# A change to a kernel

A Trainium2 kernel in raw Bass for eight cores. Each change is traced through the code before it is run; then its result is given, and at the end why.

## The inputs

From the reference program:

~~~python
kernel_name = 'mk_conv_attn_hybrid_d2_conv_nchw96_83e6d9'
~~~

The reference program's inputs, by name, type and shape, before any split over the cores:

~~~text
x: float32 [8, 96, 56, 56]
L0_conv_w_qkv: float32 [288, 96]
L0_conv_b_qkv: float32 [288]
L0_conv_w_dm: float32 [49, 64, 7, 7]
L0_conv_b_dm: float32 [49]
L0_conv_bias_table: float32 [49, 3]
L0_conv_w_proj: float32 [96, 96]
L0_conv_b_proj: float32 [96]
L1_attn_Wqkv: float32 [96, 288]
L1_attn_bqkv: float32 [288]
L1_attn_Wff: float32 [96, 96]
L1_attn_bff: float32 [96]
L1_ffn_W1: float32 [384, 96]
L1_ffn_b1: float32 [384]
L1_ffn_W2: float32 [96, 384]
L1_ffn_b2: float32 [96]
~~~

## The kernel

This version passes the check below. Parts that the changes do not touch are left out, as marked.

~~~python
import concourse.bass as bass
from concourse import mybir
from contextlib import ExitStack
F32, F32R, BF16 = mybir.dt.float32, mybir.dt.float32r, mybir.dt.bfloat16
F16, F8 = mybir.dt.float16, mybir.dt.float8e5
ALU = mybir.AluOpType
ACT = mybir.ActivationFunctionType
AX = mybir.AxisListType
CORES = 8
C, H, W = 96, 56, 56
N = H * W
NH, HD, WIN = 3, 32, 7
NO = WIN * WIN
PAD = WIN // 2
HP, WP = H + 2 * PAD, W + 2 * PAD
CA = C + 1
ROWS2 = H // 2
ROWP = HP // 2
NP = 7
TILES = 15
# ... lines 21 to 24 left out
ZERO, HALF, TWO, MTWO, ONE, MONE, INF = range(NP)
# ... lines 26 to 32 left out
KH = 2 * HD
# ... lines 34 to 38 left out
T = 4
# ... lines 40 to 42 left out
T = 4
QW = T + WIN - 1
NQ = QW * QW
NB1 = W // T
NB = NB1 * NB1
HB = NB // 2
UNITS = NH * 4
SEG, LEAD = 131, 30
NCH = 7
CP = N // NCH
CB = NB // NCH
SR = CP // W + 2 * PAD
VR = 6
# ... lines 56 to 58 left out
STRIPS = 5
PT = CP // 4
LH, LD = 6, 16
FF = 3
CHAIN = 4
NW = 16
AV = (("value_sum", 0, 0), ("windows", 0, 2), ("windows", 0, 3), ("project", 1), ("tok_split", 2),
      ("value_sum", 0, 1), ("tok_n", 2), ("residual", 1), ("windows", -1, 0), ("value_sum", 0, 2), ("tok_t", 1),
      ("value_sum", 0, 3), ("windows", -1, 1), ("gram", 2))
# ... lines 68 to 86 stand in the diff
        for k in range(NP):
            out.append(("conv", h, k, 0))
            if h or k:
                out.append(("evac", h - (k == 0), (k - 1) % NP))
            out += early.get((h, k), [])
            if h and 1 <= k < 5:
                out.append(("soft_max", 4 * h - 5 + k))
            out += mid.get((h, k), [])
            if GROUPS[k] == 2:
                out.append(("conv", h, k, 1))
            if h == 0 and k + 2 < NP:
                out.append(("w", k + 2))
            ahead = NP * h + k + 2
            if ahead < NP * NH:
                out.append(("qk", *divmod(ahead, NP)))
            if h and 1 <= k < 5:
                out.append(("soft_exp", 4 * h - 5 + k))
            if h and 2 <= k < 6:
                out.append(("probs", 4 * h - 6 + k))
            out += late.get((h, k), [])
            if h == 1 and k == 0:
                out.append(("quantise",))
            elif h and prep < 11:
                out.append(("prep", prep))
# ... lines 111 to 121 stand in the diff
            if 0 <= t < NCH:
                if what == "windows":
                    out += [("windows", t * 7 + q) for q in range(*ZSUB[m[0]]) if t * 7 + q >= 6]
                elif what == "value_sum":
                    out += [("value_sum", t * ZG + m[0])] + ONCE.get(t * ZG + m[0], [])
                else:
                    out.append((what, t, *m))
    out.append(("gram_sum",))
    out += [("chain", c) for c in range(CHAIN)]
    for k in range(NCH + 3):
        for what, behind, *m in SLOT:
            if what == "attn":
                out += [("attn", t) for t in (range(2) if k == 0 else (k + 1,)) if t < NCH]
# ... lines 135 to 138 left out
def build(nc, x_d, w_qkv, b_qkv, w_dm, b_dm, table, w_proj, b_proj, wqkv1, bqkv1, wff, bff,
          w1, b1, w2, b2, out_d):
    ctx = ExitStack()
    with ctx:
        def sb(name, shape, dt=F32):
            return ctx.enter_context(nc.sbuf_tensor(name, shape, dt))
        x_img = x_d.rearrange("b c h w -> (b c) (h w)")
        out_img = out_d.rearrange("b c h w -> (b c) (h w)")
        PS = [ctx.enter_context(nc.psum_tensor(f"bank{b}", [128, 512], F32)) for b in range(8)]
# ... lines 148 to 151 left out
        prep_ps = PS[7]
        win_ps, z_ps = (PS[2], PS[0], PS[1]), PS[6:8]
        proj_ps, tok1_ps, gram_ps = PS[5], PS[3], PS[4]
        tok_t_ps = PS[5]
        token_ps, attn_ps = (PS[3], PS[0]), (PS[6], PS[7])
        hid_ps, y_ps = (PS[5], PS[4], PS[1]), PS[2]
        ident = sb("ident", [128, 128])
        identb = sb("identb", [128, 128], BF16)
        x1 = sb("x1", [C, N])
# ... lines 161 to 174 left out
        wpt = sb("wpt", [C, C])
        ph = sb("ph", [CA, NH, C])
# ... lines 177 to 180 left out
        wqt = sb("wqt", [C, CA])
# ... lines 182 to 185 left out
        w1t = sb("w1t", [C, FF * 128], BF16)
        w2t = sb("w2t", [128, FF, C], BF16)
        b1q = sb("b1q", [128, FF]); b2q = sb("b2q", [C, 1])
        with ExitStack() as conv_ctx:
# ... lines 190 to 192 left out
            pl = conv_ctx.enter_context(nc.sbuf_tensor("pl", [128, NP, PN], F32))
            qkh, qkl = (conv_ctx.enter_context(nc.sbuf_tensor(n, [128, NP, PN], F32R)) for n in ("qkh", "qkl"))
            wch, wcl = (conv_ctx.enter_context(nc.sbuf_tensor(n, [128, 2 * NP - 1, YT * 2 * NO], F32R))
# ... lines 196 to 198 left out
        strips = [sb(f"strip{t}", [CA, NB1 * SR * QW]) for t in range(STRIPS)]
        assert 2 * VR * 4 * 128 * 2 + 2 * NB1 * SR * QW * 4 <= (6 + 4 + 2 + NP) * PN * 4
        z_sb = sb("z_sb", [CA, 2, CB * NH * T * T])
        zx = sb("zx", [128, N])
        xo = sb("xo", [C, 2, CP])
# ... lines 204 to 217 stand in the diff
        s_w1 = ws[:, 384:672].rearrange("p (m c) -> p m c", m=FF)
        s_w2 = ws[0:C, 672:1056]
        s_b1 = ws[:, 1056:1059]
        s_b2 = ws[0:C, 1059:1060]
        s_w1q = ws[:, 1064:1136].bitcast(F8).rearrange("p (m c) -> p m c", m=FF)
        s_w2q = ws[0:C, 1136:1232].bitcast(F8)
        s_b1q = ws[:, 1232:1233].bitcast(F8)[:, 0:FF]
        s_b2q = ws[0:C, 1233:1234].bitcast(F8)[:, 0:1]
        s_w1b = ws[:, 1240:1384].bitcast(BF16).rearrange("p (m c) -> p m c", m=FF)
        s_w2b = ws[0:C, 1384:1576].bitcast(BF16)
        dm_n = KH * WIN
        s_ah = ah[:, :, :].rearrange("p b n -> p (b n)").bitcast(F32)
        s_raw = s_ah[0:NO, 0:dm_n * WIN]
        s_ring = s_ah[0:NO, 0:WSLOTS * KH * (WIN + 2)].rearrange("p (k n) -> p k n", k=WSLOTS)
        s_tap = al[:, :, :].rearrange("p b n -> p (b n)").bitcast(F32)[0:NO, 0:WIN * KH * (WIN + 2)]
# ... lines 233 to 239 stand in the diff
         lt_ok mx_ok sub_ok ex_ok sm_ok rs_ok exw_ok pt_ok ah_ok al_ok
# ... lines 241 to 250 stand in the diff
         lt_ok, mx_ok, sub_ok, ex_ok, sm_ok, rs_ok, exw_ok, pt_ok, ah_ok, al_ok,
# ... lines 252 to 263 stand in the diff
            return NP * h + k
        def raw_bank(n):
            return raw_ps[n] if n < len(raw_ps) else raw_ps[0]
        def conv_bank(gg):
            return conv_ps[gg % 3][0:2 * NO, 0:MN]
        def conv_released(e, gg):
            h, k = divmod(gg, NP)
            if k in KACT:
                e.wait_ge(ev_act, len(KACT) * h + KACT.index(k) + 1)
            else:
                e.wait_ge(ev_free, len(KDVE) * h + KDVE.index(k) + 1)
        def weight(k, grp):
# ... lines 276 to 281 stand in the diff
            if k in (ZERO, INF):
                return s_tap[:, 3 if k == INF else 4 * grp, :]
            return s_ring[:, (2 * (k - HALF) + grp) % WSLOTS, :]
        def combined(k, grp):
            n = (2 * (k - HALF) + grp) % WSLOTS
            return s_ring[:, n:n + 1, KH:KH * (WIN + 1)]
        def wt_bank(k, grp):
            return wt_ps[weight(k, grp) % 2][:, 0:YT * 2 * NO]
        def diagonal(slot, vy):
            flat = exw[:, slot * 2 + vy, 0:T * (SEG + 1)]
            return flat.rearrange("p (x s) -> p x s", s=SEG + 1)[:, :, LEAD:LEAD + WIN * QW]\
                .rearrange("p x (i j) -> p x i j", j=QW)[:, :, :, 0:WIN]
        def unit(g):
            return g // 2 % 2, g // 4, g % 2
        def lt_bank(g):
            return PS[6] if g % 2 and g < UNITS - 2 else PS[3]
# ... lines 298 to 305 left out
            return lt_bank(g) if vy else pt_ps
        def probs_ps(g, vy):
            return probs_bank(g, vy)[0:NQ, 0:T * HB].rearrange("p (b x) -> p b x", x=T)
        def win_v(q):
# ... lines 310 to 315 stand in the diff
                    stages[what](*a)
        block = ctx.enter_context(nc.Block())
        @block.sync
        def _(e):
            for k in range(2):
                e.dma_start(x1[:, k * N // 2:(k + 1) * N // 2], x_img[:, k * N // 2:(k + 1) * N // 2])\
                 .then_inc(x_in[k], 16)
            for dst, src in (
                    (s_qkv, w_qkv.rearrange("(m o) c -> o m c", m=3)),
                    (wqk[C:CA, :, 0:HD], b_qkv[0:C].rearrange("(a h o) -> a h o", a=1, h=NH)),
                    (wqk[C:CA, :, HD:2 * HD], b_qkv[C:2 * C].rearrange("(a h o) -> a h o", a=1, h=NH))):
                e.dma_start(dst, src, allow_slow_non_contiguous=True).then_inc(w_qk_in, 16)
            e.dma_start(s_raw, w_dm.rearrange("o c y x -> o (c y x)")).then_inc(w_dm_in, 16)
            for dst, src in (
# ... lines 330 to 339 left out
                e.dma_start(dst, src, allow_slow_non_contiguous=True).then_inc(w_in, 16)
            def ffn_out(t):
                e.wait_ge(o_ok, t + 1)
                e.dma_start(out_img[:, t * CP:(t + 1) * CP], xo[:, t % 2, :]).then_inc(out_ok[t % 2], 16)
            run({"ffn_out": ffn_out})
            for k in range(2):
                e.wait_ge(out_ok[k], 16 * ((NCH + 1 - k) // 2))
        @block.gpsimd
        def _(e):
            made = [0]
            def const(ins):
                ins.then_inc(const_ok, 1)
                made[0] += 1
                e.wait_ge(const_ok, made[0])
# ... lines 354 to 370 left out
            const(e.memset(bass.AP(pl, INF * PN + TILES - 1, [[NP * PN, 128], [TILES, ROWP]]), 0.0))
            assert made[0] == N_CONST_QK
            const(e.memset(exw[:, :, :], 0.0))
            const(e.tensor_copy(identb[:, :], ident[:, :]))
            const(e.memset(mask[:, :], float(LD) ** -0.5))
            blocks(mask, LD)
            const(e.memset(bfr[0:C, :], 0.0))
            assert made[0] == N_CONST
            e.wait_ge(gn_var2, 1)
# ... lines 380 to 386 stand in the diff
                    e.wait_ge(qk_lo, NP * NH)
# ... lines 388 to 401 stand in the diff
                    assert made[0] == N_ALL
            def rstd(n):
                e.wait_ge(mv_ok, n + 1)
                e.tensor_scalar(trs[:, n % 2, :], tmv[:, n % 2, :, 1], 1e-5, None, ALU.add).then_inc(eps_ok, 1)
                e.wait_ge(eps_ok, n + 1)
                e.tensor_tensor(trs[:, n % 2, :], trs[:, n % 2, :], mhalf[0:PT, :], ALU.pow).then_inc(trs_ok, 1)
            def tok_split(t):
                e.wait_ge(th_ok, t + 1)
                e.tensor_tensor(thl[:, t % 2, :, 1, 0:CA], tok[:, t % 2, :, :],
                                thl[:, t % 2, :, 0, 0:CA], ALU.subtract).then_inc(tl_ok, 1)
            def ffn_out(t):
                e.wait_ge(y16b_ok, t + 1)
                if t >= 2:
                    e.wait_ge(out_ok[t % 2], 16 * (t // 2))
                e.tensor_tensor(xo[:, t % 2, :], x1[:, t * CP:(t + 1) * CP], y16, ALU.add).then_inc(o_ok, 1)
            run({"strip": strip_part, "tok_t": rstd, "tok_split": tok_split,
# ... lines 418 to 423 stand in the diff
            e.wait_ge(gn_var, 1)
            e.matmul(gn_ps[0:C, 0:1], gmat[:, :], gdv[:, 2:3], start=True, stop=True).then_inc(gn_mm, 1)
            e.wait_ge(const_ok, N_CONST_QK)
# ... lines 427 to 435 stand in the diff
                    e.wait_ge(ring_ok, 1)
                for grp in range(GROUPS[k]):
                    n = weight(k, grp)
                    if n >= 2:
                        e.wait_ge(wcl_ok, n - 1)
                    for yy in range(2 * YT):
# ... lines 442 to 455 stand in the diff
                g = 4 * h + n
                if h == 0:
                    e.wait_ge(wqk_ok, 3)
                    e.wait_ge(gn_var2, 1)
# ... lines 460 to 463 left out
                for f in range(2):
                    last = e.matmul(raw_bank(g)[64 * f:64 * f + 64, 0:(r1 - r0) * WP], wqk[:, h, :],
                                    xp_v[:, 2 * r0 + f:2 * r1:2, :], start=True, stop=True)
                last.then_inc(raw_mm, 1)
            def conv(h, k, part):
                gg = product(h, k)
                if part == 0:
                    if h == 0:
                        e.wait_ge(wcl_ok, weight(k, GROUPS[k] - 1) + 1)
# ... lines 473 to 475 left out
                for y in range(YT):
                    for term, (wt, src) in enumerate(((wch, qkh), (wch, qkl), (wcl, qkh))):
                        rhs = bass.AP(src, k * PN + y * TILES + part, [[NP * PN, 128], [TILES, 2], [2 * TILES, NB1], [1, NB1]])
                        last = e.matmul(conv_bank(gg), wt[:, weight(k, part), y * 2 * NO:(y + 1) * 2 * NO], rhs,
                                        start=(part == 0 and y == 0 and term == 0),
                                        stop=(part == GROUPS[k] - 1 and y == YT - 1 and term == 2))
                if part == GROUPS[k] - 1:
                    last.then_inc(conv_ok, 1)
            def prep(n):
                b = prep_ps
                if n == 0:
                    e.wait_ge(w_in, 16 * NW)
                    e.wait_ge(const_ok, N_CONST)
                else:
                    e.wait_ge(prep_ok, n)
                if n == 0:
                    ins = e.transpose(b[0:C, 0:C], s_proj, ident[0:C, 0:C])
                elif n == 1:
                    ins = e.transpose(b[0:C, 0:CA], wa[:, 0:C], ident[0:CA, 0:CA])
                elif n < 2 + FF:
                    e.wait_ge(quant_ok2, 1)
                    ins = e.transpose(b[0:C, 0:64].bitcast(BF16), s_w1b[:, n - 2, :], identb[:, :])
                elif n < 2 + 2 * FF:
                    m = n - 2 - FF
                    ins = e.transpose(b[:, 0:C // 2].bitcast(BF16), s_w2b[:, m * 128:(m + 1) * 128],
                                      identb[0:C, 0:C])
                else:
                    h = n - 2 - 2 * FF
                    ins = e.matmul(b[0:CA, 0:C], wv[h * HD:(h + 1) * HD, :], wpt[h * HD:(h + 1) * HD, :],
                                   start=True, stop=True)
                ins.then_inc(prep_pe, 1)
            def soft_max(g):
                e.wait_ge(lg_ok, LAST_LG * (g // 4 + 1))
                e.wait_ge(ev_free, len(KDVE) * (g // 4 + 1))
                if g == UNITS - 1:
                    e.wait_ge(al_ok, 2 * g)
                elif g >= 2:
                    e.wait_ge(al_ok, 2 * g - 2)
                for x in range(T):
                    last = e.transpose(lt_bank(g)[0:HB, x * 2 * NO:(x + 1) * 2 * NO], lg_v(g, x),
                                       ident[0:2 * NO, 0:2 * NO])
                last.then_inc(lt_ok, 1)
            def probs(g):
                e.wait_ge(exw_ok, g + 1)
                if g:
                    e.wait_ge(al_ok, 2 * g - 1)
                for vy in range(2):
                    o0 = LEAD - QW * (2 * (g % 2) + vy)
                    for px in range(T):
                        o = px * SEG + o0
                        last = e.transpose(probs_bank(g, vy)[0:NQ, px:T * (HB - 1) + px + 1:T],
                                           exw[:, g % 2 * 2 + vy, o:o + NQ], ident[0:HB, 0:HB])
                    last.then_inc(pt_ok, 1)
            def windows(q):
# ... lines 530 to 532 left out
                if q == 0:
                    e.wait_ge(raw_ok, 4 * NH)
# ... lines 535 to 540 left out
                for b in range(4):
                    by, bx = (4 * q + b) // NB1 - 2 * t, (4 * q + b) % NB1
                    o = (bx * SR + T * by) * QW
                    last = e.transpose(win_ps[q % 3][0:NQ, b * CA:(b + 1) * CA],
                                       strip_buf[t % STRIPS][:, o:o + NQ], ident[0:CA, 0:CA])
                last.then_inc(win_ok, 1)
            def value_sum(zg):
# ... lines 548 to 550 left out
                e.wait_ge(al_ok, 2 * UNITS if 4 * q1 > HB else 2 * UNITS - 4)
                if zg >= 2:
                    e.wait_ge(z_ok, zg - 1)
                else:
                    e.wait_ge(prep_ok, 11)
                for q in range(q0, q1):
                    for b in range(4):
                        blk = 4 * q + b
                        o = (blk - 4 * q0) * NH * T * T
                        for n, (a, v) in enumerate(((ah, vh), (al, vh), (ah, vl))):
                            last = e.matmul(z_ps[zg % 2][:, o:o + NH * T * T], v[:, q % VR, b, :],
                                            a[0:NQ, blk, :], start=(n == 0), stop=(n == 2))
                last.then_inc(z_mm, 1)
            def project(t):
# ... lines 565 to 568 left out
                for h in range(NH):
                    last = e.matmul(proj_ps[0:C, 0:CP], ph[:, h, :], zv[:, :, h * T * T:(h + 1) * T * T],
                                    start=(h == 0), stop=(h == NH - 1))
                last.then_inc(proj_ok, 1)
            def to_tokens(bank, t):
                for k in range(4):
                    last = e.transpose(bank[0:PT, k * C:(k + 1) * C],
                                       x1[:, t * CP + k * PT:t * CP + (k + 1) * PT], ident[0:C, 0:C])
                return last
            def tok_transpose(t):
                e.wait_ge(x1_ok, t + 1)
                e.wait_ge(tok_ok, t)
                e.wait_ge(al_ok, 2 * UNITS)
                to_tokens(tok1_ps, t).then_inc(tok_t, 1)
            def gram(t):
                e.wait_ge(x1_ok, min(t + 2, NCH))
# ... lines 585 to 589 left out
                for k in range(4):
                    for n, (a, b) in enumerate(((0, 0), (0, 1), (1, 0))):
                        last = e.matmul(gram_ps[:, 0:CA], thl[:, t % 2, k, a, :], thl[:, t % 2, k, b, 0:CA],
                                        start=(t == 0 and k == 0 and n == 0),
                                        stop=(t == NCH - 1 and k == 3 and n == 2))
                last.then_inc(gram_ok, 1)
            def chain(c):
                if c == 0:
                    e.wait_ge(gs_ok, 1)
                    e.wait_ge(xt_t, NCH)
                else:
                    e.wait_ge(chain_ok, c)
                lhs, rhs, m = ((gs, wa[:, 2 * C:3 * C], CA), (t_m, wa[:, C:2 * C], C),
                               (kv, wf[:, :], C), (wqt[:, :], r_m, CA))[c]
                e.matmul(hid_ps[0][0:m, 0:C], lhs, rhs, start=True, stop=True).then_inc(chain_mm, 1)
            def attn(t):
                e.wait_ge(chain_ok, CHAIN)
                e.wait_ge(t1_ok, max(t - 1, 0))
                e.matmul(attn_ps[t % 2][0:C, 0:CP], m_m[:, :], zx[0:CA, t * CP:(t + 1) * CP],
                         start=True, stop=True).then_inc(attn_mm, 1)
            def ln2(t):
                e.wait_ge(t1_ok, t + 1)
# ... lines 612 to 621 stand in the diff
                    e.wait_ge(xq_ok, t + 1)
                    for m in range(FF):
                        if t:
                            e.wait_ge(h16_ok, FF * (t - 1) + m + 1)
                        e.matmul(hid_ps[m][:, 0:CP], w1t[:, m * 128:(m + 1) * 128], xq[t % 2], start=True, stop=True)\
                         .then_inc(hid_mm, 1)
            def ffn_out(t):
                e.wait_ge(h8_ok, FF * (t + 1))
                e.wait_ge(y16_ok, t)
                for m in range(FF):
# ... lines 632 to 638 stand in the diff
        @block.scalar
        def _(e):
            def copy(out, in_):
                return e.activation(out, in_, ACT.Copy)
# ... lines 643 to 654 stand in the diff
                    scaled(wch[:, weight(k, grp), :], wt_bank(k, grp), GSCALE[k]).then_inc(wch_ok, 1)
            def raw(h, n):
                g = 4 * h + n
                e.wait_ge(raw_mm, g + 1)
                if h and n == 0:
                    e.wait_ge(xf_ok, XF_OPS * (h - 1) + XF_READY[ONE] - 1)
                r0, r1 = RAW[n]
                src = bass.AP(raw_bank(g), 0, [[512, 128], [1, 6], [WP, r1 - r0], [T, TILES]])
                copy(dx[:, :, r0 * TILES:r1 * TILES].rearrange("p s (r n) -> p s r n", n=TILES), src)\
                    .then_inc(raw_ok, 1)
            def qk(h, k):
                gg = product(h, k)
                e.wait_ge(xf_ok, XF_OPS * h + XF_READY[k])
                if h:
                    e.wait_ge(conv_ok, gg - NP + 1)
                copy(qkh[:, k, :], pl[:, k, :]).then_inc(qk_hi, 1)
            def evac(h, k):
                if k in KACT:
                    e.wait_ge(conv_ok, product(h, k) + 1)
                    e.wait_ge(ev_ok, LAST_EV * h)
                    if k == ONE:
                        e.wait_ge(ev_free, len(KDVE) * h + 1)
                    slot = {ZERO: 0, HALF: 1, TWO: 2, ONE: 2}[k]
                    copy(ev[:, slot, :], conv_bank(product(h, k))).then_inc(ev_act, 1)
            def quantise():
# ... lines 680 to 685 stand in the diff
            def probs(g):
                if g == 0:
                    e.wait_ge(wcl_ok, 2 * NP - 1)
                for vy in range(2):
                    e.wait_ge(pt_ok, 2 * g + vy + 1)
                    copy(probs_v(ah, g, vy), probs_ps(g, vy)).then_inc(ah_ok, 1)
            def windows(q):
                e.wait_ge(win_ok, q + 1)
                if q == 0:
                    e.wait_ge(const_ok, N_WIN)
                if q >= VR:
                    e.wait_ge(z_mm, group_of_quad(q - VR) + 1)
                copy(vh[:, q % VR, :, 0:CA], win_v(q)).then_inc(vh_ok, 1)
            def value_sum(zg):
# ... lines 700 to 703 left out
                n0, n1 = (4 * NH * T * T * b for b in ZSUB[sub])
                copy(z_sb[:, t % 2, n0:n1], z_ps[zg % 2][0:CA, 0:n1 - n0]).then_inc(z_ok, 1)
            def tok_split(t):
                e.wait_ge(tok_ok, t + 1)
                if t >= 2:
                    e.wait_ge(gram_ok, t - 1)
                else:
                    e.wait_ge(const_ok, N_ALL)
                copy(thl[:, t % 2, :, 0, 0:CA], tok[:, t % 2, :, :]).then_inc(th_ok, 1)
# ... lines 713 to 727 stand in the diff
                e.wait_ge(h8_ok, max(f - 1, 0))
                h = h16[:, f % 2, :]
                copy(h, hid_ps[m][:, 0:CP]).then_inc(h16_ok, 1)
                if m < FF - 1:
                    e.wait_ge(h16_ok, f + 1)
                    e.activation(h, h, ACT.Relu, bias=b1q[:, m:m + 1]).then_inc(h16b_ok, 1)
            def ffn_out(t):
# ... lines 735 to 742 stand in the diff
            e.memset(s_tap.rearrange("p k (y c) -> p k y c", c=KH)[:, :, 0:WIN + 2:WIN + 1, :], 0.0).then_inc(dm_pad_ok, 1)
            for k in range(NCH):
                if k in (0, NCH // 2):
                    e.wait_ge(x_in[k // 3], 16)
                last = e.bn_stats(gst[:, k, :], x1[:, k * CP:(k + 1) * CP])
            last.then_inc(gst_ok, 1)
# ... lines 749 to 753 left out
            e.tensor_tensor(gdv[:, 1:2], gmv[:, 0:1], gdv[:, 0:1], ALU.subtract).then_inc(gn_mean, 1)
# ... lines 755 to 760 left out
            e.wait_ge(w_qk_in, 16 * 3)
            e.tensor_scalar(wqk[C:CA, :, 0:HD], wqk[C:CA, :, 0:HD], scale, None, ALU.mult).then_inc(wqk_ok, 1)
            e.wait_ge(wqk_pe, 1)
            e.tensor_scalar(wqk[0:C, :, 0:HD], PS[6][0:C, 0:C].rearrange("p (h o) -> p h o", h=NH), scale,
                            None, ALU.mult).then_inc(wqk_ok, 1)
            e.wait_ge(wqk_pe, 2)
            e.tensor_copy(wqk[0:C, :, HD:2 * HD], PS[7][0:C, 0:C].rearrange("p (h o) -> p h o", h=NH))\
             .then_inc(wqk_ok, 1)
            e.wait_ge(gn_rs, 1)
# ... lines 770 to 775 stand in the diff
                    e.wait_ge(comb_ok, mixes[0])
                mixes[0] += 1
                e.scalar_tensor_tensor(out, a, by, b, ALU.mult, ALU.add).then_inc(comb_ok, 1)
            def combine(k):
# ... lines 780 to 786 stand in the diff
                    e.wait_ge(ring_ok, 1)
                elif 2 * (k - HALF) >= WSLOTS:
                    e.wait_ge(wt_pe, weight(k - WSLOTS // 2, 1) + 1)
                mixed(combined(k, 0), mix(1, 2), by, mix(0, 1))
                mixed(combined(k, 1), tap(5, 6), by, mix(2, 3))
                assert mixes[0] == COMB_READY[k]
            def weights_low(k):
                for grp in range(GROUPS[k]):
                    n = weight(k, grp)
                    e.wait_ge(wch_ok, n + 1)
                    e.scalar_tensor_tensor(wcl[:, n, :], wt_bank(k, grp), GSCALE[k], wch[:, n, :].bitcast(F32),
                                           ALU.mult, ALU.subtract).then_inc(wcl_ok, 1)
            steps = [0]
            def stepped(out, a, by, b):
# ... lines 801 to 803 left out
                e.scalar_tensor_tensor(out, a, by, b, ALU.mult, ALU.add).then_inc(xf_ok, 1)
            def flat(t, a, b):
                return t[:, a:b, :].rearrange("p s n -> p (s n)")
            def transform(h, step):
                if h:
                    e.wait_ge(qk_lo, NP * (h - 1) + XF_FREE[step])
# ... lines 810 to 831 left out
            def bias():
                e.wait_ge(w_in, 16 * NW)
                e.tensor_scalar(bo[:, :], bo[:, :], bdm[:, 0:1], None, ALU.add).then_inc(bias_ok, 1)
            def quantise():
                e.wait_ge(w_in, 16 * NW)
                e.tensor_copy(s_w1q, s_w1, saturate=False)
                e.tensor_copy(s_w2q, s_w2, saturate=False)
                e.tensor_copy(s_b1q, s_b1, saturate=False)
                e.tensor_copy(s_b2q, s_b2, saturate=False).then_inc(quant_ok, 1)
                e.wait_ge(quant_ok, 1)
                e.tensor_copy(s_w1b, s_w1q)
# ... lines 843 to 862 stand in the diff
            def evac(h, k):
                if k not in KDVE:
                    return
                m = conv_bank(product(h, k))
# ... lines 867 to 870 left out
                e.wait_ge(conv_ok, product(h, k) + 1)
                if k == MTWO:
                    e.wait_ge(ev_act, len(KACT) * h + 3)
                    e.tensor_tensor(c, e2, m, ALU.add).then_inc(ev_ok, 1)
                    e.tensor_tensor(d, e2, m, ALU.subtract).then_inc(ev_free, 1)
# ... lines 876 to 878 left out
                    e.scalar_tensor_tensor(v1, d, 4.0, eh, ALU.mult, ALU.add).then_inc(ev_ok, 1)
                    e.wait_ge(ev_ok, n0 + 2)
                    e.tensor_tensor(v0, v0, e0, ALU.add).then_inc(ev_ok, 1)
                    e.scalar_tensor_tensor(c, c, 16.0, eh, ALU.mult, ALU.add).then_inc(ev_ok, 1)
                    e.wait_ge(ev_ok, n0 + 3)
                    e.scalar_tensor_tensor(d, d, 64.0, eh, ALU.mult, ALU.add).then_inc(ev_ok, 1)
                elif k == MONE:
# ... lines 886 to 889 left out
                    e.scalar_tensor_tensor(e1, e1, bh, m, ALU.add, ALU.subtract).then_inc(ev_free, 1)
                    e.wait_ge(lt_ok, 4 * h)
                    e.wait_ge(comb_ok, COMB_READY[MONE])
# ... lines 893 to 895 left out
                    e.scalar_tensor_tensor(lg[:, 1, :], v1, 0.5, e1, ALU.mult, ALU.add).then_inc(lg_ok, 1)
                    e.scalar_tensor_tensor(lg[:, 2, :], c, 0.25, a, ALU.mult, ALU.add).then_inc(lg_ok, 1)
                    e.scalar_tensor_tensor(d, d, 0.125, e1, ALU.mult, ALU.add).then_inc(ev_ok, 1)
# ... lines 899 to 901 left out
            def soft_max(g):
# ... lines 903 to 909 left out
            def soft_exp(g):
# ... lines 911 to 915 left out
                if g == 0:
                    e.wait_ge(const_ok, N_CONST)
                e.wait_ge(pt_ok, max(2 * g - 2, 0))
                for vy in range(2):
                    last = e.tensor_tensor(
# ... lines 921 to 923 left out
                last.then_inc(exw_ok, 1)
            def probs(g):
                for vy in range(2):
                    e.wait_ge(ah_ok, 2 * g + vy + 1)
                    e.tensor_tensor(probs_v(al, g, vy), probs_ps(g, vy), probs_v(ah, g, vy), ALU.subtract)\
                     .then_inc(al_ok, 1)
            def windows(q):
# ... lines 931 to 933 left out
            def residual(t):
                e.wait_ge(proj_ok, t + 1)
                e.wait_ge(xb_ok, 1)
                for br in range(2):
# ... lines 938 to 940 left out
                    last = e.tensor_tensor(rows, pv, rows, ALU.add)
                last.then_inc(x1_ok, 1)
            def token_stats(n, bank):
                for k in range(4):
                    last = e.bn_stats(tst[:, n % 2, k, :], bank[0:PT, k * C:(k + 1) * C])
                last.then_inc(st_ok, 1)
                e.wait_ge(st_ok, n + 1)
                for k in range(4):
                    last = e.bn_aggr(tmv[:, n % 2, k, :], tst[:, n % 2, k, :])
                last.then_inc(mv_ok, 1)
            def normalise(n, bank, out, done, **kw):
                e.wait_ge(trs_ok, n + 1)
                for k in range(4):
                    last = e.tensor_scalar(out[:, k, 0:C], bank[0:PT, k * C:(k + 1) * C], tmv[:, n % 2, k, 0:1],
                                           trs[:, n % 2, k:k + 1], ALU.subtract, ALU.mult, **kw)
                last.then_inc(done, 1)
# ... lines 957 to 964 left out
            def gram_sum():
                e.wait_ge(gram_ok, NCH)
                e.tensor_copy(gs, gram_ps[0:CA, 0:CA]).then_inc(gs_ok, 1)
            def chain(c):
                e.wait_ge(chain_mm, c + 1)
                b = hid_ps[0]
                if c == 0:
                    ins = e.tensor_copy(t_m, b[0:CA, 0:C])
                elif c == 1:
                    ins = e.tensor_tensor(kv, b[0:C, 0:C], mask[:, :], ALU.mult)
                elif c == 2:
                    ins = e.tensor_copy(r_m, b[0:C, 0:C])
                else:
                    ins = e.tensor_tensor(m_m[:, :], b[0:CA, 0:C], bfr[:, :], ALU.add)
                ins.then_inc(chain_ok, 1)
            def attn(t):
                e.wait_ge(attn_mm, t + 1)
                v = x1[:, t * CP:(t + 1) * CP]
                e.tensor_tensor(v, attn_ps[t % 2][0:C, 0:CP], v, ALU.add).then_inc(t1_ok, 1)
            def ln2(t):
# ... lines 985 to 992 stand in the diff
                if m == 0 and t >= 2:
                    e.wait_ge(y_mm, t - 1)
                if m == FF - 1:
                    e.wait_ge(h16_ok, f + 1)
                if m < FF - 1:
                    e.wait_ge(h16b_ok, (FF - 1) * t + m + 1)
                else:
                    e.tensor_scalar(h, h, b1q[:, m:m + 1], 0.0, ALU.add, ALU.max).then_inc(h16c_ok, 1)
                    e.wait_ge(h16c_ok, t + 1)
                e.tensor_copy(h8[:, t % 2, m, :], h, saturate=False).then_inc(h8_ok, 1)
# ... lines 1003 to 1009 stand in the diff
_INS = ["x", "L0_conv_w_qkv", "L0_conv_b_qkv", "L0_conv_w_dm", "L0_conv_b_dm", "L0_conv_bias_table",
        "L0_conv_w_proj", "L0_conv_b_proj", "L1_attn_Wqkv", "L1_attn_bqkv", "L1_attn_Wff", "L1_attn_bff",
        "L1_ffn_W1", "L1_ffn_b1", "L1_ffn_W2", "L1_ffn_b2"]
def kernel(**inputs):
# ... lines 1014 to 1018 left out
    for name in _INS:
        a = np.ascontiguousarray(inputs[name])
        for core in range(CORES):
            maps[core][f"in_{name}"] = a[core:core + 1] if name == "x" else a
        shape = maps[0][f"in_{name}"].shape
        args.append(nc.dram_tensor(f"in_{name}", shape, mybir.dt.from_np(a.dtype), kind="ExternalInput").ap())
    args.append(nc.dram_tensor("out_0", (1, C, H, W), F32, kind="ExternalOutput").ap())
# ... lines 1026 to 1028 left out
~~~

## The check

Each version is built for the chip and then run in the instruction-level simulator with its race detector on. The run must end, and the outputs must be finite and agree with the reference within bounds. A version can fail by a data race, a semaphore race, a deadlock, NaN or inf, wrong values, a read of memory that it has not written, or a refusal by the build. The simulator fills memory that was never written with NaN and refuses most reads of bytes that still belong to an earlier tile.

## Change 1, to the kernel above

~~~diff
--- before.py
+++ after.py
@@ -68,19 +68,19 @@
 ONCE = {0: [("soft_max", UNITS - 2)], 1: [("soft_exp", UNITS - 2)], 2: [("probs", UNITS - 2)],
         3: [("soft_max", UNITS - 1)], 4: [("soft_exp", UNITS - 1), ("strip", 5)], 6: [("probs", UNITS - 1)],
         8: [("strip", 6)]}
-SLOT = (("ln2_n", 1), ("attn", 0), ("hidden", 2, 0), ("ln2", 0), ("q_bf16", 1), ("hidden", 2, 1),
+SLOT = (("ln2_n", 1), ("attn", 0), ("hidden", 2, 0), ("ln2", 0), ("hidden", 2, 1),
         ("hidden", 2, 2), ("ffn_out", 3), ("xq", 1), ("ffn_bias", 3))
 def group_of_quad(q):
     return q // 7 * ZG + (q % 7) // 2
 def order():
-    out = [("spin", 0, 18), ("single",), ("w", ZERO)] + [("raw", 0, n) for n in range(4)]
-    out += [("xf", 0, 0), ("qk", 0, 0), ("comb", HALF), ("w", HALF), ("qk", 0, 1), ("comb", TWO)]
-    early = {(0, 0): [("xf", 0, 1)], (0, 1): [("xf", 0, 2)], (0, 2): [("xf", 0, 3)], (0, 5): [("xf", 1, 0)],
+    out = [("single",), ("w", ZERO)] + [("raw", 0, n) for n in range(4)]
+    out += [("xf", 0, 0), ("qk", 0, 0), ("comb", HALF)]
+    early = {(0, 0): [("w", HALF), ("qk", 0, 1), ("comb", TWO), ("xf", 0, 1)], (0, 1): [("xf", 0, 2)], (0, 2): [("xf", 0, 3)], (0, 5): [("xf", 1, 0)],
              (1, 0): [("xf", 1, 1)], (1, 5): [("xf", 2, 0)], (2, 0): [("xf", 2, 1)]}
     late = {(0, 0): [("comb", MTWO)], (0, 1): [("comb", ONE)], (0, 2): [("comb", MONE), ("bias",)],
             (0, 3): [("raw", 1, 1)], (0, 4): [("raw", 1, 3)], (1, 1): [("xf", 1, 2)], (1, 2): [("raw", 2, 1)],
             (1, 3): [("raw", 2, 3), ("xf", 1, 3)], (2, 1): [("xf", 2, 2)], (2, 3): [("xf", 2, 3)],
-            (2, 4): [("strip", 0), ("strip", 1)]}
+            (2, 4): [("strip", t) for t in range(4)]}
     mid = {(0, 3): [("raw", 1, 0)], (0, 4): [("raw", 1, 2)], (1, 2): [("raw", 2, 0)], (1, 3): [("raw", 2, 2)]}
     prep = 0
     for h in range(NH):
@@ -111,11 +111,11 @@
                 prep += 1
     out += [("turn", 0), ("windows", 0)]
     out += [("evac", NH - 1, INF)]
-    out += [("strip", t) for t in range(2, 5)]
+    out.append(("strip", 4))
     g = UNITS - 4
-    out += [("turn", 1), ("turn", 2), ("spin", 1, 8), ("soft_max", g), ("soft_max", g + 1), ("windows", 1),
-            ("spin", 1, 16), ("soft_exp", g), ("turn", 3), ("probs", g), ("windows", 2), ("soft_exp", g + 1),
-            ("turn", 4), ("windows", 3), ("probs", g + 1), ("turn", 5), ("windows", 4), ("windows", 5)]
+    out += [("turn", 1), ("turn", 2), ("spin", 3), ("soft_max", g), ("soft_max", g + 1), ("spin", 6), ("soft_exp", g),
+            ("soft_exp", g + 1), ("turn", 3), ("spin", 3), ("probs", g), ("windows", 1), ("probs", g + 1),
+            ("windows", 2), ("turn", 4), ("windows", 3), ("turn", 5), ("windows", 4), ("windows", 5)]
     for k in range(NCH + 2):
         for what, behind, *m in AV:
             t = k - behind
@@ -204,14 +204,14 @@
         tok = sb("tok", [PT, 2, 4, CA])
         thl = sb("thl", [PT, 2, 4, 2, 128], F16)
         q8 = sb("q8", [PT, 4, C], F8)
-        qb = sb("qb", [PT, 4, C], BF16)
+        zn = sb("zn", [PT, 4, C])
         h16 = sb("h16", [128, 2, CP], F16)
         h8 = sb("h8", [128, 2, FF, CP], F8)
         strip_buf = [t[:, :] for t in strips]
         s0, s1 = strip_buf[0], strip_buf[1]
         gs, t_m = s0[:, 0:CA], s0[:, CA:CA + C]
         kv, r_m = (s0[0:C, CA + k * C:CA + (k + 1) * C] for k in (1, 2))
-        xq = [s1[0:C, k * CP // 2:(k + 1) * CP // 2].bitcast(BF16) for k in range(2)]
+        xq = [s1[0:C, k * CP // 4:(k + 1) * CP // 4].bitcast(F8) for k in range(2)]
         y16 = s1[0:C, CP:CP + CP // 2].bitcast(F16)
         s_qkv = ws[0:C, 0:3 * C].rearrange("p (m c) -> p m c", m=3)
         s_proj = ws[0:C, 288:384]
@@ -233,7 +233,7 @@
         s_tap = s_tap.rearrange("p (k n) -> p k n", k=WIN)
         s_mix = lg[0:NO, :, :].rearrange("p x n -> p (x n)")[:, 0:3 * dm_n].rearrange("p (k n) -> p k n", k=3)
         names = """
-         x_in0 x_in1 w_dm_in w_qk_in w_in const_ok dm_pad_ok wqk_pe wqk_ok wt_pe wch_ok wcl_ok tap_ok ring_ok comb_ok
+         x_in0 x_in1 w_dm_in w_qk_in w_in const_ok dm_pad_ok wqk_pe wqk_ok wt_pe wch_ok wcl_ok tap_ok tapd_ok ring_ok comb_ok
          quant_ok quant_ok2 prep_pe prep_ok bias_ok
          gst_ok gn_st gn_mm gn_mean gn_var gn_var2 geps_ok gn_rs xn_ok xb_ok raw_mm raw_ok xf_ok
          qk_hi qk_lo conv_ok ev_act ev_free ev_ok lg_ok
@@ -241,10 +241,10 @@
          strip_ok win_ok vh_ok vl_ok z_mm z_ok proj_ok x1_ok
          tok_t st_ok mv_ok eps_ok trs_ok tok_ok th_ok tl_ok gram_ok xt_t
          gs_ok chain_mm chain_ok
-         attn_mm t1_ok t1_t q8_ok qb_ok xq_t xq_ok
+         attn_mm t1_ok t1_t zn_ok q8_ok xq_t xq_ok
          hid_mm h16_ok h16b_ok h16c_ok h8_ok y_mm y16_ok y16b_ok o_ok out_ok0 out_ok1"""
         S = {n: ctx.enter_context(nc.semaphore(n)) for n in names.split()}
-        (x_in0, x_in1, w_dm_in, w_qk_in, w_in, const_ok, dm_pad_ok, wqk_pe, wqk_ok, wt_pe, wch_ok, wcl_ok, tap_ok, ring_ok, comb_ok,
+        (x_in0, x_in1, w_dm_in, w_qk_in, w_in, const_ok, dm_pad_ok, wqk_pe, wqk_ok, wt_pe, wch_ok, wcl_ok, tap_ok, tapd_ok, ring_ok, comb_ok,
          quant_ok, quant_ok2, prep_pe, prep_ok, bias_ok,
          gst_ok, gn_st, gn_mm, gn_mean, gn_var, gn_var2, geps_ok, gn_rs, xn_ok, xb_ok, raw_mm, raw_ok, xf_ok,
          qk_hi, qk_lo, conv_ok, ev_act, ev_free, ev_ok, lg_ok,
@@ -252,12 +252,13 @@
          strip_ok, win_ok, vh_ok, vl_ok, z_mm, z_ok, proj_ok, x1_ok,
          tok_t, st_ok, mv_ok, eps_ok, trs_ok, tok_ok, th_ok, tl_ok, gram_ok, xt_t,
          gs_ok, chain_mm, chain_ok,
-         attn_mm, t1_ok, t1_t, q8_ok, qb_ok, xq_t, xq_ok,
+         attn_mm, t1_ok, t1_t, zn_ok, q8_ok, xq_t, xq_ok,
          hid_mm, h16_ok, h16b_ok, h16c_ok, h8_ok, y_mm, y16_ok, y16b_ok, o_ok, out_ok0, out_ok1) = \
             [S[n] for n in names.split()]
         out_ok, x_in = (out_ok0, out_ok1), (x_in0, x_in1)
         N_CONST_GN, N_CONST_QK, N_CONST, N_WIN, N_ALL = 3, 9, 15, 17, 20
         xp_v = xp[:, :].rearrange("p (r c) -> p r c", c=WP)
+        x1_high = x1[:, 0:512].bitcast(BF16).rearrange("p (n two) -> p n two", two=2)[:, :, 1]
         x1_rows = x1[:, :].rearrange("p (r c) -> p r c", c=W)
         XN_ROWS = ((0, 32), (32, H))
         def product(h, k):
@@ -276,6 +277,10 @@
             return 2 * k + grp
         def tap(x0, x1):
             return s_tap[:, x0:x1, KH:KH * (WIN + 1)]
+        def tap_src(x0, x1, step):
+            return s_raw.rearrange("p (c y x) -> p x y c", y=WIN, x=WIN)[:, x0:x1:step]
+        def tap_dst(x0, x1, step):
+            return s_tap.rearrange("p x (y c) -> p x y c", c=KH)[:, x0:x1:step, 1:WIN + 1, :]
         def mix(n0, n1):
             return s_mix[:, n0:n1, :]
         def turned(k, grp):
@@ -310,6 +315,8 @@
             return win_ps[q % 3][0:NQ, 0:4 * CA].rearrange("p (b c) -> p b c", c=CA)
         def strip_wait(e, t):
             e.wait_ge(strip_ok, t + 1)
+        def xq_bank(t):
+            return token_ps[t % 2][0:C, 0:CP].rearrange("p (k n) -> p k n", k=4)
         def run(stages):
             for what, *a in ORDER:
                 if what in stages:
@@ -380,7 +387,8 @@
             e.tensor_scalar(gdv[:, 3:4], gdv[:, 3:4], 1e-5, None, ALU.add).then_inc(geps_ok, 1)
             e.wait_ge(geps_ok, 1)
             e.tensor_tensor(gdv[:, 3:4], gdv[:, 3:4], mhalf[0:C, 0:1], ALU.pow).then_inc(gn_rs, 1)
-            e.wait_ge(tap_ok, 3)
+            e.wait_ge(tap_ok, 2)
+            e.wait_ge(tapd_ok, 1)
             e.memset(s_ring.rearrange("p k (y c) -> p k y c", c=KH)[:, :, 0:WIN + 2:WIN + 1, :], 0.0).then_inc(ring_ok, 1)
             def strip_part(t):
                 if t == 0:
@@ -388,14 +396,16 @@
                     const(e.memset(vh[:, :, :, CA:128], 0.0))
                     const(e.memset(vl[:, :, :, CA:128], 0.0))
                     assert made[0] == N_WIN
-                elif 1 < t < STRIPS:
-                    e.wait_ge(al_ok, 2 * UNITS - 4)
+                elif t in (2, 3):
+                    e.wait_ge(conv_ok, NP * (NH - 1) + (1 if t == 2 else 5))
+                elif t == 4:
+                    e.wait_ge(al_ok, 2 * UNITS)
                 elif t >= STRIPS:
                     e.wait_ge(win_ok, 7 * (t - STRIPS + 1))
                 src = bass.AP(xp, 2 * T * t * WP, [[HP * WP, CA], [T, NB1], [WP, SR], [1, QW]])
                 dst = strip_buf[t % STRIPS].rearrange("p (b y x) -> p b y x", y=SR, x=QW)
                 e.tensor_copy(dst, src).then_inc(strip_ok, 1)
-                if t == 2:
+                if t == 4:
                     const(e.memset(tok[:, :, :, C:CA], 1.0))
                     const(e.memset(thl[:, 0, :, :, CA:128], 0.0))
                     const(e.memset(thl[:, 1, :, :, CA:128], 0.0))
@@ -418,6 +428,14 @@
                  "ln2": lambda t: rstd(NCH + t), "ffn_out": ffn_out})
         @block.tensor
         def _(e):
+            def spin(count, bank):
+                for n in range(count):
+                    e.matmul(bank[:, 0:512], x1_high[:, 0:128], x1_high[:, 0:512], start=True, stop=True)
+            def spin_seam(count):
+                e.wait_ge(prep_ok, 11)
+                spin(count, prep_ps)
+            e.wait_ge(x_in0, 16)
+            spin(7, tok1_ps)
             e.wait_ge(const_ok, N_CONST_GN)
             e.wait_ge(gn_st, 1)
             e.matmul(gn_ps[0:C, 0:1], gmat[:, :], gmv[:, 0:1], start=True, stop=True).then_inc(gn_mm, 1)
@@ -427,9 +445,13 @@
             e.wait_ge(w_qk_in, 16 * 3)
             for m in range(2):
                 e.transpose(PS[6 + m][0:C, 0:C], s_qkv[:, m, :], ident[0:C, 0:C]).then_inc(wqk_pe, 1)
+            spin(6, tok1_ps)
             def weights(k):
                 if k in (ZERO, INF):
-                    e.wait_ge(tap_ok, 1 if k == ZERO else 2)
+                    if k == ZERO:
+                        e.wait_ge(tap_ok, 1)
+                    else:
+                        e.wait_ge(tapd_ok, 1)
                     e.wait_ge(dm_pad_ok, 1)
                 else:
                     e.wait_ge(comb_ok, COMB_READY[k])
@@ -442,14 +464,6 @@
                         last = e.transpose(wt_bank(k, grp)[:, yy * NO:(yy + 1) * NO],
                                            turned(k, grp)[:, yy * KH:yy * KH + 2 * KH], ident[0:NO, 0:NO])
                     last.then_inc(wt_pe, 1)
-            def spin(late, count):
-                if late:
-                    e.wait_ge(prep_ok, 11)
-                else:
-                    e.wait_ge(const_ok, N_CONST)
-                for n in range(count):
-                    e.matmul((prep_ps if late else tok1_ps)[:, 0:256], identb[:, :], ident[:, :].bitcast(BF16),
-                             start=True, stop=True)
             def turn(q):
                 windows(q)
             def raw(h, n):
@@ -612,10 +626,9 @@
                 e.wait_ge(xq_ok, max(t - 1, 0))
                 to_tokens(token_ps[t % 2], t).then_inc(t1_t, 1)
             def xq_part(t):
-                e.wait_ge(qb_ok, t + 1)
+                e.wait_ge(q8_ok, t + 1)
                 for k in range(4):
-                    last = e.transpose(token_ps[t % 2][0:C, k * PT // 2:(k + 1) * PT // 2].bitcast(BF16),
-                                       qb[:, k, :], identb[0:PT, 0:PT])
+                    last = e.matmul(xq_bank(t)[:, k, :], q8[:, k, :], identb[0:PT, 0:PT], start=True, stop=True)
                 last.then_inc(xq_t, 1)
             def hidden(t, part):
                 if part == 0:
@@ -632,7 +645,7 @@
                     last = e.matmul(y_ps[0:C, 0:CP], w2t[:, m, :], h8[:, t % 2, m, :],
                                     start=(m == 0), stop=(m == FF - 1))
                 last.then_inc(y_mm, 1)
-            run({"spin": spin, "turn": turn, "w": weights, "raw": raw, "conv": conv, "prep": prep, "soft_max": soft_max, "probs": probs,
+            run({"spin": spin_seam, "turn": turn, "w": weights, "raw": raw, "conv": conv, "prep": prep, "soft_max": soft_max, "probs": probs,
                  "windows": lambda q: windows(q) if q >= VR else None, "value_sum": value_sum, "project": project,
                  "tok_t": tok_transpose, "gram": gram, "chain": chain,
                  "attn": attn, "ln2": ln2, "xq": xq_part, "hidden": hidden, "ffn_out": ffn_out})
@@ -643,12 +656,9 @@
             def scaled(out, in_, by):
                 return e.activation(out, in_, ACT.Copy, scale=by)
             def single():
-                src = s_raw.rearrange("p (c y x) -> p x y c", y=WIN, x=WIN)
-                dst = s_tap.rearrange("p x (y c) -> p x y c", c=KH)[:, :, 1:WIN + 1, :]
                 e.wait_ge(w_dm_in, 16)
-                copy(dst[:, 0:5:4], src[:, 0:5:4]).then_inc(tap_ok, 1)
-                copy(dst[:, 1:4], src[:, 1:4]).then_inc(tap_ok, 1)
-                copy(dst[:, 5:7], src[:, 5:7]).then_inc(tap_ok, 1)
+                copy(tap_dst(0, 5, 4), tap_src(0, 5, 4)).then_inc(tap_ok, 1)
+                copy(tap_dst(5, 7, 1), tap_src(5, 7, 1)).then_inc(tap_ok, 1)
             def weights_high(k):
                 for grp in range(GROUPS[k]):
                     e.wait_ge(wt_pe, weight(k, grp) + 1)
@@ -680,6 +690,20 @@
                 e.wait_ge(w_in, 16 * NW)
                 e.wait_ge(xn_ok, len(XN_ROWS))
                 e.activation(x1[:, :], x1[:, :], ACT.Identity, bias=bp[:, 0:1]).then_inc(xb_ok, 1)
+            def prep(n):
+                e.wait_ge(prep_pe, n + 1)
+                b = prep_ps
+                if n == 0:
+                    ins = copy(wpt[:, :], b[0:C, 0:C])
+                elif n == 1:
+                    ins = copy(wqt[:, :], b[0:C, 0:CA])
+                elif n < 2 + FF:
+                    ins = copy(w1t[:, (n - 2) * 128:(n - 1) * 128], b[0:C, 0:64].bitcast(BF16))
+                elif n < 2 + 2 * FF:
+                    ins = copy(w2t[:, n - 2 - FF, :], b[:, 0:C // 2].bitcast(BF16))
+                else:
+                    ins = copy(ph[:, n - 2 - 2 * FF, :], b[0:CA, 0:C])
+                ins.then_inc(prep_ok, 1)
             def soft_max(g):
                 e.wait_ge(sub_ok, g + 1)
                 e.activation(ex[:, g % 2, :, :], ex[:, g % 2, :, :], ACT.Exp).then_inc(ex_ok, 1)
@@ -713,15 +737,11 @@
             def gram(t):
                 e.wait_ge(gram_ok, t + 1)
                 copy(zx[0:CA, t * CP:(t + 1) * CP], tok_t_ps[0:CA, 0:CP]).then_inc(xt_t, 1)
-            def q_bf16(t):
-                e.wait_ge(q8_ok, t + 1)
-                e.wait_ge(xq_t, t)
-                copy(qb[:, :, :], q8[:, :, :]).then_inc(qb_ok, 1)
             def xq_part(t):
                 e.wait_ge(xq_t, t + 1)
                 if t >= 2:
                     e.wait_ge(hid_mm, FF * (t - 1))
-                copy(xq[t % 2], token_ps[t % 2][0:C, 0:CP // 2].bitcast(BF16)).then_inc(xq_ok, 1)
+                e.activation(xq[t % 2].rearrange("p (k n) -> p k n", k=4), xq_bank(t), ACT.Copy, saturate=False).then_inc(xq_ok, 1)
             def hidden(t, m):
                 f = FF * t + m
                 e.wait_ge(hid_mm, f + 1)
@@ -735,8 +755,8 @@
                 e.wait_ge(y_mm, t + 1)
                 e.wait_ge(o_ok, t)
                 copy(y16, y_ps[0:C, 0:CP]).then_inc(y16_ok, 1)
-            run({"single": single, "w": weights_high, "raw": raw, "qk": qk, "evac": evac, "quantise": quantise, "soft_max": soft_max, "probs": probs,
-                 "windows": windows, "value_sum": value_sum, "tok_split": tok_split, "gram": gram, "q_bf16": q_bf16,
+            run({"single": single, "w": weights_high, "raw": raw, "qk": qk, "evac": evac, "quantise": quantise, "prep": prep, "soft_max": soft_max, "probs": probs,
+                 "windows": windows, "value_sum": value_sum, "tok_split": tok_split, "gram": gram,
                  "xq": xq_part, "hidden": hidden, "ffn_out": ffn_out})
         @block.vector
         def _(e):
@@ -770,6 +790,9 @@
             for r0, r1 in XN_ROWS:
                 e.tensor_scalar(xp_v[0:C, PAD + r0:PAD + r1, PAD:PAD + W], x1_rows[:, r0:r1, :], gdv[:, 0:1],
                                 gdv[:, 3:4], ALU.subtract, ALU.mult).then_inc(xn_ok, 1)
+            def single():
+                e.wait_ge(w_dm_in, 16)
+                e.tensor_copy(tap_dst(1, 4, 1), tap_src(1, 4, 1)).then_inc(tapd_ok, 1)
             mixes = [0]
             def mixed(out, a, by, b):
                 if mixes[0]:
@@ -780,7 +803,8 @@
                 first, by = {HALF: (0.25, 0.5), TWO: (4.0, 2.0), MTWO: (4.0, -2.0), ONE: (1.0, 1.0),
                              MONE: (1.0, -1.0)}[k]
                 if k in (HALF, TWO, ONE):
-                    e.wait_ge(tap_ok, 3)
+                    e.wait_ge(tap_ok, 2)
+                    e.wait_ge(tapd_ok, 1)
                     mixed(mix(0, 2), tap(2, 4), first, tap(0, 2))
                     mixed(mix(2, 3), tap(6, 7), first, tap(4, 5))
                 if k == HALF:
@@ -843,20 +867,6 @@
                 e.tensor_copy(b1q[:, :], s_b1q)
                 e.tensor_copy(b2q[:, :], s_b2q)
                 e.tensor_copy(s_w2b, s_w2q).then_inc(quant_ok2, 1)
-            def prep(n):
-                e.wait_ge(prep_pe, n + 1)
-                b = prep_ps
-                if n == 0:
-                    ins = e.tensor_copy(wpt[:, :], b[0:C, 0:C])
-                elif n == 1:
-                    ins = e.tensor_copy(wqt[:, :], b[0:C, 0:CA])
-                elif n < 2 + FF:
-                    ins = e.tensor_copy(w1t[:, (n - 2) * 128:(n - 1) * 128], b[0:C, 0:64].bitcast(BF16))
-                elif n < 2 + 2 * FF:
-                    ins = e.tensor_copy(w2t[:, n - 2 - FF, :], b[:, 0:C // 2].bitcast(BF16))
-                else:
-                    ins = e.tensor_copy(ph[:, n - 2 - 2 * FF, :], b[0:CA, 0:C])
-                ins.then_inc(prep_ok, 1)
             def qk(h, k):
                 e.wait_ge(qk_hi, product(h, k) + 1)
                 e.tensor_tensor(qkl[:, k, :], pl[:, k, :], qkh[:, k, :].bitcast(F32), ALU.subtract).then_inc(qk_lo, 1)
@@ -985,8 +995,17 @@
                 e.wait_ge(t1_t, t + 1)
                 token_stats(NCH + t, token_ps[t % 2])
             def ln2_n(t):
-                e.wait_ge(qb_ok, t)
-                normalise(NCH + t, token_ps[t % 2], q8[:, :, :], q8_ok, saturate=False)
+                bank = token_ps[t % 2][0:PT, 0:4 * C].rearrange("p (k c) -> p k c", c=C)
+                e.wait_ge(trs_ok, NCH + t + 1)
+                e.wait_ge(q8_ok, t)
+                n = (NCH + t) % 2
+                e.tensor_tensor(zn[:, :, :], bank, tmv[:, n, :, 0].unsqueeze(2).to_broadcast([PT, 4, C]), ALU.subtract)\
+                 .then_inc(zn_ok, 1)
+                e.wait_ge(zn_ok, t + 1)
+                e.wait_ge(xq_t, t)
+                e.tensor_tensor(q8[:, :, :], zn[:, :, :], trs[:, n, :].unsqueeze(2).to_broadcast([PT, 4, C]), ALU.mult,
+                                saturate=False)\
+                 .then_inc(q8_ok, 1)
             def hidden(t, m):
                 f = FF * t + m
                 h = h16[:, f % 2, :]
@@ -1003,7 +1022,7 @@
             def ffn_bias(t):
                 e.wait_ge(y16_ok, t + 1)
                 e.tensor_scalar(y16, y16, b2q[:, 0:1], None, ALU.add).then_inc(y16b_ok, 1)
-            run({"comb": combine, "w": weights_low, "xf": transform, "bias": bias, "quantise": quantise, "prep": prep, "qk": qk,
+            run({"single": single, "comb": combine, "w": weights_low, "xf": transform, "bias": bias, "quantise": quantise, "qk": qk,
                  "evac": evac, "soft_max": soft_max, "soft_exp": soft_exp, "probs": probs, "windows": windows,
                  "residual": residual, "tok_t": tok_transpose, "tok_n": tok_n, "gram_sum": gram_sum, "chain": chain,
                  "attn": attn, "ln2": ln2, "ln2_n": ln2_n, "hidden": hidden, "ffn_bias": ffn_bias})
~~~

### Trace

1. The hunks in order.
 - `SLOT` loses `q_bf16`. `order()` drops `("spin", 0, 18)`, moves w HALF, qk(0,1) and comb TWO behind conv(0,0,0), puts strips 0..3 at (2,4), and reorders the seam.
 - `qb` becomes fp32 `zn`, and `xq` becomes F8. Semaphores `tapd_ok` and `zn_ok` come in; `qb_ok` goes.
 - Helpers are added: `x1_high`, `tap_src`, `tap_dst`, `xq_bank`.
 - GpSimd changes: the ring memset's waits, the waits of strips 2..4, and the last constants, which move from t==2 to t==4.
 - PE changes: spins of 7 and 6 on PS[3], `spin_seam` on PS[7], INF waiting on `tapd_ok`, and xq as matmuls.
 - ACT takes prep, two tap copies and an F8 xq copy. DVE takes taps 1..3 and a two-step `ln2_n`.

2. Early spins. `x1_high` covers x1 columns 0..511, upper halves, on 96 partitions. `lhsT` is [96,128], `rhs` [96,512], output [128,512] fp32, which is exactly one bank. `e.wait_ge(x_in0, 16)` covers columns 0..1567, so the bytes have landed. The column step of 2 is inside the range the Trainium skill gives for a fast weight load. The only early writer of x1 is ACT `quantise`, after ACT has waited on `raw_mm`, whose matmuls follow both spins on PE; matmuls complete in program order, so the write follows the reads.

3. Does a spin on PS[3] meet a reader of that bank? The second spin follows the transposes into PS[6] and PS[7], which DVE reads. The bank of `gn_ps` and the `raw_ps`/`wt_ps` tables are in left-out lines. Removed code wrote PS[3] at nearly this spot after only `const_ok`, which orders no DVE read of `gn_ps`. The printed lines give no conflict, though the bank table itself is unseen.

4. The removed spin also held PE's wait for `N_CONST`. Who leaned on it? `identb` is read by prep, where n == 0 waits `const_ok, N_CONST` itself, and then by xq much later. `exw` and `mask` are covered by DVE's own `N_CONST` wait at `soft_exp` g == 0. `ident` falls under `N_CONST_QK`, still waited on. Nothing is lost.

5. Taps. ACT writes 0,4 (`tap_ok` 1) and 5,6 (`tap_ok` 2); DVE writes 1,2,3 (`tapd_ok` 1); together all seven. ZERO reads taps 0 and 4 after `tap_ok` 1. INF reads tap 3 after `tapd_ok` 1. `combine` waits for both counts. `s_ring` lies over `s_raw`; its memset waits for `tap_ok` 2 and `tapd_ok` 1, so every read of `s_raw` is over, and `combine` reaches the ring only after `ring_ok`. DVE runs `single` after `gn_rs`, and GpSimd reaches the memset after producing `gn_rs`: no cycle.

6. The move behind conv(0,0,0). That conv needs `wcl_ok` 2, both ZERO groups, from w ZERO before the loop. Then w HALF, qk(0,1), comb TWO, xf(0,1), conv(0,0,1), and w TWO at the end of the trip: comb TWO still precedes w TWO, and qk(0,1) precedes conv(0,1,0). The comb order HALF, TWO, MTWO stays, so the `COMB_READY` assertions hold. Could w HALF disturb conv's open group, if a wt bank were conv bank 0? w TWO, in the old order, was written while product 0 was still unevacuated, so those banks must differ.

7. Strips. One strip is 14*14*10*4 = 7840 bytes. `PN` is taken as 15*31 = 465, or 1860 bytes a plane, though its line is left out. With vh and vl at 12288 bytes in front, as the assert suggests, strip 2 spans 27968..35808 and strip 3 35808..43648. `pl` spans 22368..35388 and `qkh` begins at 35392.
 - Strip 2 touches pl planes 3..6 and qkh plane 0. Strip 0's `qk_lo, NP * NH` covers pl; `conv_ok` 14+1 = 15 covers plane 0.
 - Strip 3 touches qkh planes 0..4, ending inside plane 4 (42832..44692). `conv_ok` 14+5 = 19 covers products 14..18, those five planes. The match is exact.
 - Strip 4 reaches qkh 4..6 and early qkl; it waits `al_ok` 24.

8. Can strip 4's wait hang GpSimd? `al_ok` 24 comes from probs(11), `ONCE[6]`, that is value_sum t=1 sub 2 in slot k=1. The GpSimd stages `tok_t` and `tok_split` for t=0 come later in order. Windows of t=4 come later still, and strip 5 merely queues behind. The constants go 17 to 20 at t==4, and ACT `tok_split` waits `N_ALL`. The wait on `al_ok` is stronger than the old 20, so the memsets meet no live bytes they did not meet before.

9. The seam. soft_max(8) and (9) use PS[3] and PS[6], needing `al_ok` 14 and 16. soft_exp(9) now precedes probs(8): its wait is `pt_ok` 16, probs 0..7, with its own `exw` slot 1. probs(9) needs `al_ok` 17, from probs(8). turn 3 reuses PS[2] after windows 0; turn 4 follows windows 1, and turn 5 follows windows 2. The order has no cycle.

10. `spin_seam` fills PS[7] after `prep_ok` 11, so ACT's prep reads are done. It reads x1, which ACT rewrote in `quantise`; that precedes prep on ACT's strict FIFO, and `prep_ok` 11 follows. DVE's residual writes x1 only after `proj_ok`, later on PE.

11. Prep on ACT. PE prep n waits `prep_ok` n, ACT waits `prep_pe` n+1, both at one place in `ORDER`. ACT may read PSUM as bf16 and copies values unchanged. PE still gates on `prep_ok`.

12. `ln2_n`. `zn` takes one PSUM and one SBUF input, legal for VectorE. Trip 0: `trs_ok` 8, zn, `zn_ok` 1, q8, `q8_ok` 1. Trip 1: `q8_ok` 1 guards zn, and `xq_t` 1 guards q8. Last, t=6: `trs_ok` 14, `q8_ok` 6, `xq_t` 6. The removed `qb_ok` wait is replaced by `xq_t`, the true reader. A later rstd overwrites `trs` only after a later DVE `mv_ok`. The rounding is still subtract, multiply, one F8 cast.

13. xq. PE waits `q8_ok` t+1, which follows zn's read of the bank, then writes four [96,112] pieces, 448 columns. Each has `start=True` on disjoint columns with nothing accumulating, so clearing the bits loses no data. Identity products are exact, and the F8 cast restores the same values. xq slots are 112 words each, clear of `y16` at word 448. Reuse is guarded by `hid_mm` and by `xq_ok` t-1 in ln2. Mixed F8 and BF16 operands already occur in `w2t` with `h8`. `saturate=False` on `tensor_tensor` and `activation` is new here; the Trainium skill does not say whether the builder takes it.

14. Space: `zn` adds 768 bytes net, a small growth. Forecast: no fault stands. The riskiest new access is strip 3 over `qkh`, closed by `conv_ok` 19; what remains is the unseen bank tables and the new keywords. A pass is expected.

Verdict before the run: it passes the check (chance of passing: 83 in 100).

### Result

The version passed the check. It also gave the right result on a Trainium2 chip.

## Why change 1 passed

A near version failed with a data race:

~~~text
RaceCondition: Single-core race (core 0)
WRITE(tok) without proper synchronization with prior op READ(wch) which is PE instruction #690, but this WRITE is only synchronized with PE instructions through #655.
Prior Instruction I-1082 :  PE Matmult out=[dt.float32@bank1_set:[[512, 98], [1, 392]]] in=[dt.float32r@qkl_set+2326:[[3255, 128], [15, 2], [30, 14], [1, 14]], dt.float32r@wch_set+4312:[[5096, 128], [1, 98]]] start_tensor_calc=False stop_tensor_calc=False tile_size=(128, 128) tile_position=(0, 0) 
Current Instruction I-142 :  PL Memset out=[dt.float32@tok_set+96:[[776, 112], [97, 8]]] mode=Const constant=1065353216  update:S[const_ok]++1
~~~

From that version to this one:

~~~diff
--- before.py
+++ after.py
@@ -406,5 +406,5 @@
                 dst = strip_buf[t % STRIPS].rearrange("p (b y x) -> p b y x", y=SR, x=QW)
                 e.tensor_copy(dst, src).then_inc(strip_ok, 1)
-                if t == 2:
+                if t == 4:
                     const(e.memset(tok[:, :, :, C:CA], 1.0))
                     const(e.memset(thl[:, 0, :, :, CA:128], 0.0))
~~~

The easiest place to break was the pair of edits in `strip_part`. Strip 2 no longer waits for `al_ok` 20. For t == 2 it waits `conv_ok` for `NP * (NH - 1) + 1` = 15, which says only that product 14 (head 2, k = 0) has finished. That suffices for the strip's own copy. It does not suffice for the constant memsets that followed it: the message shows `tok` sharing bytes with `wch`, which head 2's later convolutions still read.

The change therefore moves the block to `if t == 4:`, behind `e.wait_ge(al_ok, 2 * UNITS)`. Count 24 comes from probs(11), through ACT's `ah_ok` and PE's `pt_ok`. Those transposes follow every convolution on PE, where matmuls complete in program order.

The near version keeps `if t == 2:`, and the detector reports exactly that gap. The memset of `tok` is ordered only through PE #655, while #690 still reads `wch` at 4312 = 11 × 392. That is weight 11, so k = 5, part 1; the `qkl` offset 2326 = 5 × 465 + 1 agrees. The head is 2: products 5 and 12, the same k in heads 0 and 1, precede product 14 on PE, so `conv_ok` 15 already covers them.

The deciding rule, from the message, is that a write by one engine needs a wait covering another engine's last prior read of the same bytes.

The trace in hindsight. Step 8 decided it. It placed the moved constants behind `al_ok` 24 and noted that this is stronger than the old 20. It did not name the bytes at risk, `tok` over `wch`, and step 14 ranked strip 3 over `qkh` as riskier, so the protecting line was found without its hazard.



Steps 3 and 6 rested on left-out bank tables, and step 7 on a left-out `PN`. The message's row of 3255 = 7 × 465 confirms that `PN`. The pass settles that the builder takes `saturate=False` on `tensor_tensor` and `activation`, and that no bank clash was reported with the spins. The correct chip result is a separate observation.

To carry over. When a wait in front of a copy is loosened to fit that copy's own bytes, check every other write that followed under the old wait, here constant memsets into overlaid buffers, against the last reader of what lies beneath.
